# A change to a kernel

A Trainium2 kernel in Tile for eight cores. Each change is traced through the code before it is run; then its result is given, and at the end why.

## The inputs

From the reference program:

~~~python
kernel_name = 'mk_seq_preln_d1_jaxref_r8_f338ad'
_drawn_inputs = setup_float32
def setup_float32(seed: int=0):
    np.random.seed(seed)
    _w = jnp.asarray
    def _L0_attn_setup():
        import jax, jax.numpy as jnp
        import numpy as np
        B, S, E, H, D = (4, 256, 128, 16, 64)
        def _large_negative_number(dtype):
            return jnp.asarray(-0.7 * jnp.finfo(dtype).max, dtype=dtype)
        key = jax.random.key(0)
        k1, k2, k3 = jax.random.split(key, 3)
        x = jax.random.normal(k1, (B, S, E), dtype=jnp.float32)
        qkv_w = jax.random.normal(k2, (E, H, 3 * D), dtype=jnp.float32) * (1.0 / np.sqrt(E))
        qkv_b = jnp.zeros((H, 3 * D), dtype=jnp.float32)
        out_w = jax.random.normal(k3, (H, D, E), dtype=jnp.float32) * (1.0 / np.sqrt(H * D))
        out_b = jnp.zeros((E,), dtype=jnp.float32)
        return {'x': x, 'qkv_w': qkv_w, 'qkv_b': qkv_b, 'out_w': out_w, 'out_b': out_b}
    _L0_attn_in = _L0_attn_setup()
    def _L0_ffn_setup():
        import jax, jax.numpy as jnp
        import numpy as np
        TOP_K = 2
        def _ffn(x, gw, uw, dw):
            return jax.nn.silu(x @ gw.T) * (x @ uw.T) @ dw.T
        key = jax.random.key(0)
        ks = jax.random.split(key, 8)
        w = lambda k, shape: jax.random.normal(k, shape, jnp.float32) * 0.02
        return dict(x=jax.random.normal(ks[0], (4, 256, 128), jnp.float32), gate_w=w(ks[1], (8, 128)), expert_gate=w(ks[2], (8, 352, 128)), expert_up=w(ks[3], (8, 352, 128)), expert_down=w(ks[4], (8, 128, 352)), shared_gate=w(ks[5], (352, 128)), shared_up=w(ks[6], (352, 128)), shared_down=w(ks[7], (128, 352)))
    _L0_ffn_in = _L0_ffn_setup()
    _d = {'L0_attn_x': _L0_attn_in['x'], 'L0_attn_qkv_w': _L0_attn_in['qkv_w'], 'L0_attn_qkv_b': _L0_attn_in['qkv_b'], 'L0_attn_out_w': _L0_attn_in['out_w'], 'L0_attn_out_b': _L0_attn_in['out_b'], 'L0_ffn_gate_w': _L0_ffn_in['gate_w'], 'L0_ffn_expert_gate': _L0_ffn_in['expert_gate'], 'L0_ffn_expert_up': _L0_ffn_in['expert_up'], 'L0_ffn_expert_down': _L0_ffn_in['expert_down'], 'L0_ffn_shared_gate': _L0_ffn_in['shared_gate'], 'L0_ffn_shared_up': _L0_ffn_in['shared_up'], 'L0_ffn_shared_down': _L0_ffn_in['shared_down']}
    _x0 = _d['L0_attn_x']
    _d['L0_attn_x'] = jax.random.normal(jax.random.fold_in(jax.random.key(0), 1), (1, 2048, 128), dtype=_x0.dtype)
    del _x0
    return _d
def setup_float32(seed=0):
    import zlib
    import numpy as np
    out = dict(_drawn_inputs(seed))
    spreads = {'L0_attn_qkv_b': (0.0, 0.1), 'L0_attn_out_b': (0.0, 0.1)}
    factors = {'L0_ffn_gate_w': 8.0,
     'L0_ffn_expert_gate': 8.0,
     'L0_ffn_expert_up': 8.0,
     'L0_ffn_expert_down': 8.0,
     'L0_ffn_shared_gate': 5.962,
     'L0_ffn_shared_up': 5.923,
     'L0_ffn_shared_down': 5.963}
    for name, (base, spread) in spreads.items():
        noise = np.random.default_rng([zlib.crc32(name.encode()), seed]).standard_normal(out[name].shape)
        drawn = base * np.exp(spread * noise) if base else spread * noise
        out[name] = jnp.asarray(drawn.astype(out[name].dtype))
    for name, factor in factors.items():
        out[name] = (out[name] * factor).astype(out[name].dtype)
    return out
def setup_inputs():
    return {k: jnp.asarray(v).astype(jnp.bfloat16) for k, v in setup_float32(0).items()}
~~~

## The kernel

This version passes the check below. Parts that the changes do not touch are left out, as marked.

~~~python
from contextlib import ExitStack
from concourse import mybir
import concourse.bass as bass
BF = mybir.dt.bfloat16
HF = mybir.dt.float16
F32 = mybir.dt.float32
U32 = mybir.dt.uint32
ACT = mybir.ActivationFunctionType
ALU = mybir.AluOpType
ET = mybir.EngineType
W8 = ("core_a", "core_b", "hbm")
GRP = [list(range(8))]
RC_LO, RC_HI = 1e-30, 1e30
PR = {"early": 1, "gE": -0.49, "sA": -7.82, "kq1": 0.44, "slip": 0.17, "age": 1.03, "S": -1.43, "E": -2.64, "PV": -0.84, "fin": -0.94, "proj": -0.87, "own": -1.38, "unit": -0.45, "unitL": -4.56, "we": -0.67, "gw": 0.81, "ws": 2.14, "f0": -1.04, "f1": 0.0, "f2": -1.12, "g2": 7.17, "up": -0.01, "gA": 2.25, "hA": -6.25, "dA": -0.18, "gB": 0.14, "uB": 1.41, "L": 2.58, "C": -5.77, "out": 4.93, "y": -5.66, "ok": 1.33}
PX = {"e82": 4.69, "gateA0": 4.45, "out1": 1.33, "up3": 1.41, "proj0": -2.03, "fin2": -3.43, "PV32": 3.41, "up4": 1.62, "weights0": 0.69, "unit3": -0.84, "upB4": -3.44, "unit2": -3.39, "gating0": 0.3, "fin6": -1.08, "ffn1": -0.37, "fin4": 1.25, "gateL1": 1.71, "ffn2": 0.68, "up5": 2.03, "PV34": 1.34, "PV16": 0.79, "proj2": 2.21, "PV4": -0.25, "PV18": 1.31, "upB5": 2.41, "fin3": -2.68, "weights1": -0.57, "PV31": 0.37, "xw3": 0.55, "PV8": 0.06, "PV11": 3.35, "gateB1": 1.07, "xw0": -0.41, "out0": -2.58, "fin1": -0.19, "xw1": -1.04, "fin5": 1.29, "kq10": -1.48, "PV6": 2.89, "PV15": -0.84, "PV27": -0.47, "up1": -1.06, "ok1": -0.22, "upB2": 0.21, "gateB2": 0.83, "proj3": -0.2, "S0": -0.01, "upB1": -0.51, "PV0": 1.4, "ffn0": -0.23, "PV17": 0.55, "PV23": 0.02, "PV12": -0.44, "PV25": -0.71, "gateB0": 1.0, "PV5": 0.5, "proj5": 0.09, "PV14": 1.77, "v01": 0.78, "gating1": -0.38, "proj8": 0.4, "unit4": -0.25, "x2b1": -0.83, "gateL0": -0.08, "ok2": -0.21, "proj6": 0.36, "gateE0": 0.2, "PV22": 0.57, "PV13": 0.63, "PV35": -1.55, "e81": -0.13, "siluL0": -0.03, "PV30": -0.02, "up6": -0.01, "gating2": -0.8, "PV3": -0.6, "PV33": -0.23, "fin7": -0.17, "siluL1": -0.4, "PV2": 0.5, "fin0": 0.47, "combine0": -0.46, "siluA0": -0.04, "PV1": -0.97, "PV21": 0.04, "PV29": -0.41, "y1": -0.21, "PV26": 0.42, "gate_w0": 0.16, "PV10": -0.54, "up2": 0.1, "x2b0": 0.13, "v00": 0.55, "unit0": -0.18}
NT = (128, 96, 32)
def input_shard_spec():
    return {
        "L0_ffn_expert_gate": (W8, None, None),
        "L0_ffn_expert_up": (W8, None, None),
        "L0_ffn_expert_down": (W8, None, None),
    }
def kernel(tc, ins, outs):
# ... lines 24 to 27 left out
    V, A, PE, GP, SP = nc.vector, nc.scalar, nc.tensor, nc.gpsimd, nc.sync
    C_ = st.enter_context(tc.sbuf_pool(name="const", bufs=1))
# ... lines 30 to 33 left out
    xnT = C_.tile([128, 2048], HF, name="xnT0")
    xnTc = [None] + [C_.tile([128, 8, 64], HF, name=f"xnT{c}") for c in (1, 2, 3)]
    recv = [C_.tile([128, 8, n], HF, name=f"recv{k}") for k, n in enumerate(NT)]
    wall = C_.tile([128, 8, 1152], BF, name="wall")
    flr = C_.tile([32, 8, 2], BF, name="flr")
    fin = [C_.tile([n, 8, 128], BF, name=f"fin{k}") for k, n in enumerate(NT)]
# ... lines 40 to 42 left out
    x0 = C_.tile([128, 4, 128], BF, name="x0")
    xsrc = x[0, 0:512, :].rearrange("(t p) e -> p t e", p=128)
    wqkv = C_.tile([128, 3, 2, 64], BF, name="wqkv")
    bqn = C_.tile([3, 2, 64], BF, name="bqn")
    xo1 = C_.tile([64, 1, 128], BF, name="xo1")
    xo23 = C_.tile([128, 1, 128], BF, name="xo23")
# ... lines 49 to 61 left out
    for nm, pre in (("e", "L0_ffn_expert_"), ("s", "L0_ffn_shared_")):
        for k, w in enumerate(("gate", "up")):
            src = ins[pre + w]
            src = src[0, :, :] if nm == "e" else src[:, :]
            t = C_.tile([88, 4, 128], BF, name=f"nat_{nm}{w}")
# ... lines 67 to 71 left out
        t = C_.tile([128, 352], BF, name=f"nat_{nm}down")
# ... lines 73 to 75 left out
    wo = C_.tile([128, 8, 128], BF, name="wo")
# ... lines 77 to 79 left out
    gwn = C_.tile([8, 128], BF, name="gwn")
    SP.dma_start(out=gwn[:], in_=ins["L0_ffn_gate_w"][:, :])
    obb = C_.tile([1, 128], BF, name="obb")
    SP.dma_start(out=obb[:], in_=ins["L0_attn_out_b"][:].unsqueeze(0))
    xo = C_.tile([128, 3, 128], BF, name="xo")
    for k, lo, q0, w in ((0, 0, 0, 64), (0, 64, 512, 64), (1, 0, 1024, 64), (1, 64, 1536, 32), (2, 0, 1792, 32)):
        SP.dma_start(out=xo[lo:lo + w, k, :], in_=own(pidS, q0, w))
    warm = C_.tile([128, 512], BF, name="warm")
    V.memset(warm[:], 0.0)
    idh = C_.tile([128, 128], HF, name="idh")
    idb = C_.tile([128, 128], BF, name="idb")
    eps = C_.tile([128, 1], F32, name="eps")
    V.memset(eps[:], 1e-5)
    idf = C_.tile([128, 128], F32, name="idf")
    GP.memset(idf[:], 0.0)
    GP.affine_select(out=idf[:], in_=idf[:], pattern=[[-1, 128]], compare_op=ALU.not_equal, fill=1.0, base=0,
                     channel_multiplier=1)
    GP.tensor_copy(out=idh[:], in_=idf[:])
    GP.tensor_copy(out=idb[:], in_=idf[:])
    VA = C_.tile([128, 16, 2, 65], HF, name="VA")
    GP.memset(VA[:, :, :, 64:65], 1.0)
    mhalf = C_.tile([128, 1], F32, name="mhalf")
    GP.memset(mhalf[:], -0.5)
    ones1 = C_.tile([1, 128], BF, name="ones1")
    GP.memset(ones1[:], 1.0)
    wsh = C_.tile([128, 1152], BF, name="wsh")
    wmine = C_.tile([128, 1152], BF, name="wmine")
# ... lines 107 to 109 left out
    iot = C_.tile([128, 8], F32, name="iot")
    GP.iota(iot[:], pattern=[[1, 8]], base=0, channel_multiplier=0, allow_small_or_imprecise_dtypes=True)
    iotL = C_.tile([128, 2], F32, name="iotL")
# ... lines 113 to 115 left out
    id4 = C_.tile([128, 32], BF, name="id4")
    for q in range(4):
        GP.tensor_copy(out=id4[32 * q:32 * q + 32, :], in_=idb[32 * q:32 * q + 32, 32 * q:32 * q + 32])
    okc = C_.tile([128, 4], F32, name="okc")
    GP.memset(okc[:], 1.0)
    onesf = C_.tile([128, 32], F32, name="onesf")
    GP.memset(onesf[:], 1.0)
    cvec = C_.tile([128, 8], F32, name="cvec")
# ... lines 124 to 126 left out
    cc = cstack.enter_context(tc.collective(
        replica_groups=GRP,
        shared_outs=[t[:] for t in (*xnTc[1:], *recv, wall, flr, *fin)], sems=13))
    sems = list(cc.sems)
    nsem = [0]
    def bcast(dst, src, **kw):
        k = nsem[0]
        nsem[0] += 1
        n = cc.remote_dma_broadcast_einops(dst, src, remote_sem=sems[k], **kw)
        cc.wait_inc(sems[k], n, acquire=[dst])
    wps = psM.tile([128, 512], F32, name="wps", tag="acc1", bufs=1)
    def warmup(n, w=128):
        for i in range(n):
            PE.matmul(wps[:, 0:w], lhsT=warm[:, 0:128], rhs=warm[:, 0:w], start=True, stop=True)
    def stats(src, mv, i, n=128):
        sts = Wk.tile([128, 6], F32, name="sts", bufs=4)
        V.bn_stats(out=sts[0:n, :], in_=src)
        V.bn_aggr(out=mv[0:n, i, :], in_=sts[0:n, :])
    def rstd_act(mv, rs, nt, n=128):
        lnv = Wk.tile([128, 4], F32, name="lnv", bufs=4)
        A.activation(out=lnv[0:n, 0:nt], in_=mv[0:n, 0:nt, 1], func=ACT.Ln, bias=eps[0:n, :])
        A.activation(out=rs[0:n, 0:nt], in_=lnv[0:n, 0:nt], func=ACT.Exp, scale=-0.5)
    def norm(eng, dst, src, mv, rs, i, n=128):
        eng.tensor_scalar(out=dst, in0=src, scalar1=mv[0:n, i, 0:1], scalar2=rs[0:n, i:i + 1], op0=ALU.subtract,
                          op1=ALU.mult)
    QT = C_.tile([128, 2048], HF, name="QT")
    KT = C_.tile([128, 2048], HF, name="KT")
    bq = C_.tile([128, 3], F32, name="bq")
    wq = [wqkv[:, k, :, :].rearrange("p h d -> p (h d)") for k in range(3)]
    mv0 = C_.tile([128, 4, 2], F32, name="mv0")
    rs0 = C_.tile([128, 4], F32, name="rs0")
    mvo = C_.tile([128, 2, 2], F32, name="mvo")
    V.memset(mvo[:], 1.0)
    rso = C_.tile([128, 2], F32, name="rso")
    xn0 = C_.tile([128, 4, 128], HF, name="xn0")
    warmup(9, 512)
    stsx = [C_.tile([128, 6], F32, name=f"stsx{t}") for t in range(4)]
    def stats2(t):
        for i in (t, t + 1):
            V.bn_stats(out=stsx[i][:], in_=x0[:, i, :])
        for i in (t, t + 1):
            V.bn_aggr(out=mv0[:, i, :], in_=stsx[i][:])
# ... lines 169 to 172 left out
    xno = C_.tile([128, 2, 128], HF, name="xno")
    xto = C_.tile([128, 2, 128], HF, name="xto")
    tps = [psM.tile([128, 2, 128], HF, name="tp", tag=f"misc{i}", bufs=1) for i in range(2)]
    tpb = psM.tile([128, 3], BF, name="tpb", tag="acc0", bufs=1)
    kps = [psS.tile([128, 1024], F32, name="kq", tag=f"s{i}", bufs=1) for i in range(2)]
    def norm_T(i):
        for t in (2 * i, 2 * i + 1):
            norm(V, xn0[:, t, :], x0[:, t, :], mv0, rs0, t)
        for t in range(2):
            PE.transpose(tps[i][:, t, :], xn0[:, 2 * i + t, :], idh[:])
    def copy_T(i):
        A.copy(out=xnT[:, 256 * i:256 * i + 256], in_=tps[i][:].rearrange("p a b -> p (a b)"))
    def kq():
        cols = slice(0, 256)
        for k in (1, 0):
            PE.matmul(kps[1 - k][:, 0:256], lhsT=wq[k], rhs=xnT[:, cols], start=True, stop=True)
    def own_T(i):
        n = 64 if i == 0 else 128
        tp = psM.tile([128, 128], HF, name="tpo", tag="acc0", bufs=1)
        PE.transpose(tp[:, 0:n], xno[0:n, i, :], idh[0:n, 0:n])
        V.tensor_copy(out=xto[:, i, 0:n], in_=tp[:, 0:n])
        for j, c in enumerate((1,) if i == 0 else (2, 3)):
            bcast(xnTc[c][:], xto[:, i, 64 * j:64 * j + 64], repeat="R p f -> S p R f")
# ... lines 196 to 198 left out
    lno = C_.tile([64, 1], F32, name="lno")
# ... lines 200 to 205 left out
    V.tensor_copy(out=bq[:], in_=tpb[:])
    norm(V, xno[0:64, 0, :], xo1[:, 0, :], mvo, rso, 0, 64)
    V.tensor_scalar_add(out=KT[:, 0:256], in0=kps[0][:, 0:256], scalar1=bq[:, 1:2])
# ... lines 209 to 213 left out
    def warm_py(n):
        for i in range(n):
            PE.matmul(state["py"][:, 3, :], lhsT=warm[:, 0:128], rhs=warm[:, 0:128], start=False, stop=False,
                      skip_group_check=True)
    class Scheduler:
        LAT = 0.18
        def __init__(self, free, ev):
            self.free, self.ev, self.procs = dict(free), dict(ev), []
            self.ring = {"misc": [13.8, 15.0], "s": [0.0, 0.0]}
            self.mode, self.dma, self.count = 128, 18.0, {}
        def spawn(self, gen, t=0.0, eng=None, off=0.0):
            nm = gen.__name__[2:]
            self.count[nm] = self.count.get(nm, -1) + 1
            p = dict(gen=gen, t=t, eng=eng, off=off, px=PX.get(f"{nm}{self.count[nm]}", 0.0))
            self.now = (t, eng)
            try:
                p["seg"] = next(gen)
                self.procs.append(p)
            except StopIteration:
                pass
# ... lines 234 to 265 left out
        def run(self):
            while self.procs:
                cand = []
                for p in self.procs:
                    r = self.start(p)
                    if r is not None:
                        off = p["seg"][3].get("off", p["off"]) + p["px"]
                        cand.append((r[0] + off - r[2], r[0], r[1], len(cand), p, r[3]))
# ... lines 274 to 278 left out
                _, _, _, k = p["seg"]
                if eng == "PE" and state["py"] is not None:
                    warm_py(int((t - self.free[eng] - 0.1) / 0.066 * 0.8))
                end = t + cost
# ... lines 283 to 285 left out
                if "acq" in k:
                    ring, hold = k["acq"]
                    _, hold[ring] = min((z, i) for i, z in enumerate(self.ring[ring]) if z is not None)
                    self.ring[ring][hold[ring]] = None
                if "rel" in k:
                    ring, hold = k["rel"]
                    self.ring[ring][hold[ring]] = end
                if "dma" in k:
                    self.dma = max(self.dma, end + 0.35) + k["dma"]
                    self.ev[k["sets"]] = (self.dma + 0.9, "DMA")
                elif "sets" in k:
# ... lines 297 to 306 left out
        def child(self, gen, off=0.0):
            t, e = self.now
            self.spawn(gen, t, e, off)
            self.now = (t, e)
    def seg(eng, cost, *deps, **k):
        return eng, cost, deps, k
    mm = lambda cols: cols / 1950.0
    psv = lambda n: (62 + n) / 960.0
    sc = Scheduler({"PE": 14.7, "ACT": 15.0, "DVE": 14.85, "POOL": 15.1, "SP": 20.0},
                   {"K0a": (14.68, "DVE"), "Q0a": (14.75, "ACT"), "xnT1": (15.0, "ACT"), "AG1": (16.9, "DMA"),
                    "xo23": (16.5, "DMA"), "we": (18.0, "DMA"), "ws": (20.0, "DMA"),
                    "misc_w": (22.0, "DMA")})
    hm_eng = lambda: GP if sc.eng == "POOL" else V
    def ev_copy(out, in_):
        if sc.eng == "ACT":
            A.copy(out=out, in_=in_)
        else:
            V.tensor_copy(out=out, in_=in_)
    xchunk = lambda c: xnTc[c][:].rearrange("p r j -> p (r j)")
    cs = lambda c: slice(512 * c, 512 * c + 512)
    def p_kq1(k):
        h = {}
        yield seg("PE", mm(256), "xnT1", acq=("misc", h))
        ps = psM.tile([128, 512], F32, name="kq1", tag=f"misc{h['misc']}", bufs=1)
        PE.matmul(ps[:, 0:256], lhsT=wq[k], rhs=xnT[:, 256:512], start=True, stop=True)
        yield seg("EV", psv(256), rel=("misc", h), sets=f"{'QK'[k]}0b")
        if sc.eng == "ACT":
            A.activation(out=(QT, KT)[k][:, 256:512], in_=ps[:, 0:256], func=ACT.Identity, bias=bq[:, k:k + 1])
        else:
            V.tensor_scalar_add(out=(QT, KT)[k][:, 256:512], in0=ps[:, 0:256], scalar1=bq[:, k:k + 1])
    def p_v0(i):
        h = {}
        yield seg("PE", mm(256), *(["xnT1"] if i else []), acq=("misc", h))
        ps = psM.tile([128, 4, 2, 64], F32, name="pv", tag=f"misc{h['misc']}", bufs=1)
        for t in range(2):
            PE.matmul(ps[:, t, :, :], lhsT=xnT[:, 256 * i + 128 * t:256 * i + 128 * t + 128], rhs=wq[2], start=True,
                      stop=True)
        yield seg("DVE", psv(256), rel=("misc", h), sets=f"V0{'ab'[i]}")
        V.tensor_copy(out=VA[:, 2 * i:2 * i + 2, :, 0:64], in_=ps[:, 0:2])
    def p_proj(c, k):
        h = {}
        yield seg("PE", mm(512), f"AG{c}", acq=("misc", h))
        ps = psM.tile([128, 512], F32, name="pk", tag=f"misc{h['misc']}", bufs=1)
        if k < 2:
            PE.matmul(ps[:], lhsT=wq[k], rhs=xchunk(c), start=True, stop=True)
        else:
            for i in range(4):
                PE.matmul(ps[:, 128 * i:128 * i + 128], lhsT=xchunk(c)[:, 128 * i:128 * i + 128], rhs=wq[2], start=True,
                          stop=True)
        yield seg("EV", psv(512), rel=("misc", h), sets=f"{'QKV'[k]}{c}")
        if k < 2 and sc.eng == "ACT":
            A.activation(out=(QT, KT)[k][:, cs(c)], in_=ps[:], func=ACT.Identity, bias=bq[:, k:k + 1])
# ... lines 359 to 362 left out
    def p_own23():
        yield seg("DVE", 0.2, "xo23")
        sts = Wk.tile([128, 6], F32, name="sts", bufs=4)
        V.bn_stats(out=sts[:], in_=xo23[:, 0, :])
        yield seg("DVE", 0.08)
        V.bn_aggr(out=mvo[:, 1, :], in_=sts[:])
        yield seg("DVE", 0.07)
        ve = C_.tile([128, 1], F32, name="veo")
        V.tensor_scalar_add(out=ve[:], in0=mvo[:, 1, 1:2], scalar1=1e-5)
        yield seg("POOL", 0.5)
        GP.tensor_tensor(out=rso[:, 1:2], in0=ve[:], in1=mhalf[:], op=ALU.pow)
        yield seg("DVE", 0.25)
        norm(V, xno[:, 1, :], xo23[:, 0, :], mvo, rso, 1)
        h = {}
        yield seg("PE", mm(128), acq=("misc", h))
        tp = psM.tile([128, 128], HF, name="tpo", tag=f"misc{h['misc']}", bufs=1)
        PE.transpose(tp[:], xno[:, 1, :], idh[:])
        yield seg("DVE", 0.13, rel=("misc", h))
        V.tensor_copy(out=xto[:, 1, :], in_=tp[:])
        for c in (2, 3):
            yield seg("POOL", 0.06, dma=0.37, sets=f"AG{c}")
            bcast(xnTc[c][:], xto[:, 1, 64 * (c - 2):64 * (c - 2) + 64], repeat="R p f -> S p R f")
    groups = []
    for m in range(8):
# ... lines 387 to 392 left out
        gl = [dict(m=m, segs=[(h, kb + i, 0, 256, 512 * h + 256 * i) for h in range(2) for i in range(2)], lo=0, hi=1024,
                   mask=False) for kb in range(0, kq, 2)]
        gl.insert(max(0, len(gl) - 1) if m in (2, 4, 6) else 0, tri)
        gl[-1]["last"] = True
        groups += gl
    accs = [[] for _ in range(8)]
    Pp = st_ps.enter_context(tc.sbuf_pool(name="P", bufs=6))
    NG = len(groups)
    kv = lambda nm, kb: (f"{nm}0a" if kb < 2 else f"{nm}0b") if kb < 4 else f"{nm}{kb // 4}"
    def p_S():
        for i, g in enumerate(groups):
# ... lines 404 to 408 left out
            s = psS.tile([128, 1024], F32, name="s", tag=f"s{g['h']['s']}", bufs=1)
# ... lines 410 to 417 left out
    def p_exp(i, g, s):
        lo, hi = g["lo"], g["hi"]
        deps = [("PV", i - 6)] if i >= 6 else []
        yield seg("ACT", 0.051 + (hi - lo) / 1200, *deps, rel=("s", g["h"]), off=PR["E"], sets=("E", i))
        p = Pp.tile([128, 1024], BF, name="p")
        A.activation(out=p[:, lo:hi], in_=s[:, lo:hi], func=ACT.Exp, scale=0.125)
        g["p"] = p
        if g["mask"]:
            yield seg("POOL", 0.71, off=PR["E"], sets=("P", i))
            for o in (128, 384):
                ap = p[:, 128:896].rearrange("p (h q) -> p h q", h=2)[:, :, o - 128:o]
                GP.affine_select(out=ap, in_=ap, pattern=[[0, 2], [1, 128]], compare_op=ALU.is_ge, fill=0.0, base=0,
                                 channel_multiplier=-1)
    def p_PV(i, g):
# ... lines 432 to 437 left out
        for (t, h, kb, o) in todo:
            for r in range(2):
                first = len(accs[m]) == r
                if first:
                    accs[m].append(psM.tile([128, 2, 2, 65], F32, name=f"acc{m}_{r}", tag=f"acc{r}", bufs=1))
# ... lines 443 to 447 left out
    rcA = C_.tile([128, 8, 4], F32, name="rcA")
    Ons = {}
    def p_fin(m):
        yield seg("DVE", 0.34)
        a0 = Wk.tile([128, 2, 2, 65], F32, name="a0")
        flat = lambda z: z[:].rearrange("p a b c -> p (a b c)")
        V.tensor_copy(out=flat(a0), in_=flat(accs[m][0]))
        yield seg("DVE", 0.34, sets=("fin", m))
        a1 = Wk.tile([128, 2, 2, 65], F32, name="a1")
        V.tensor_tensor(out=flat(a1), in0=flat(accs[m][1]), in1=flat(a0), op=ALU.add)
        yield seg("DVE", 0.1)
        V.reciprocal(out=rcA[:, m, :], in_=a1[:, :, :, 64].rearrange("p a b -> p (a b)"))
        yield seg("DVE", 0.335, sets=("On", m))
        On = Wk.tile([128, 2, 128], HF, name="On", bufs=8)
        V.tensor_tensor(out=On[:].rearrange("p t (h d) -> p (t h) d", h=2),
                        in0=a1[:, :, :, 0:64].rearrange("p t h d -> p (t h) d"),
                        in1=rcA[:, m, :].unsqueeze(2).to_broadcast([128, 4, 64]), op=ALU.mult)
        Ons[m] = On
    UNITS = [((0, 1), 0, 0, 64), ((2, 3), 0, 64, 64), ((4, 5), 1, 0, 64), ((6,), 1, 64, 32), ((7,), 2, 0, 32)]
    def p_unit(u):
# ... lines 468 to 472 left out
        tp = psM.tile([128, 4, 128], HF, name="otp", tag=f"misc{h['misc']}", bufs=1)
        for t in range(nt):
            PE.transpose(tp[:, t, :], Ons[ms[t // 2]][:, t % 2, :], idh[:])
        yield seg("DVE", 0.07 + 0.00064 * 128 * nt, rel=("misc", h), off=off)
        snd = Wk.tile([128, 8 * w], HF, name=f"snd{w}")
        V.tensor_scalar_add(out=snd[:], in0=tp[:, 0:nt, :].rearrange("p a b -> p (a b)"), scalar1=bq[:, 2:3])
        yield seg("POOL", 0.06, dma=0.37, sets=f"A2A{u}", off=off)
        bcast(recv[k][:, :, lo:lo + w], snd[:].rearrange("p (s f) -> p s f", s=8), rearrange="R p S f -> S p R f")
    gwT = C_.tile([128, 8], F32, name="gwT")
    def p_gate_w():
        h = {}
        yield seg("PE", mm(64), "misc_w", acq=("misc", h))
        ps = psM.tile([128, 8], BF, name="gtp", tag=f"misc{h['misc']}", bufs=1)
        PE.transpose(ps[:], gwn[:], idb[0:8, 0:8])
        yield seg("DVE", 0.07, rel=("misc", h), sets="gwT")
        V.tensor_copy(out=gwT[:], in_=ps[:])
    def p_weights(nm, dst):
        for k in range(2):
            h = {}
            yield seg("PE", mm(352), "w" + nm, acq=("misc", h))
            ps = psM.tile([128, 4, 88], BF, name="wtp", tag=f"misc{h['misc']}", bufs=1)
            for b in range(4):
                PE.transpose(ps[:, b, :], nat[nm, k][:, b, :], idb[0:88, 0:88])
            yield seg("DVE", 0.3, rel=("misc", h))
            V.tensor_copy(out=dst[:, 384 * k:384 * k + 352], in_=ps[:].rearrange("p b f -> p (b f)"))
        h = {}
        yield seg("PE", mm(384), acq=("misc", h))
        ps2 = psM.tile([128, 3, 128], BF, name="wtp2", tag=f"misc{h['misc']}", bufs=1)
        for b in range(3):
            n = 128 if b < 2 else 96
            PE.transpose(ps2[0:n, b, :], nat[nm, 2][:, 128 * b:128 * b + n], idb[:])
        yield seg("DVE", 0.35, rel=("misc", h), sets="W" + nm)
        V.tensor_copy(out=dst[:, 768:1024], in_=ps2[:, 0:2, :].rearrange("p a b -> p (a b)"))
        V.tensor_copy(out=dst[0:96, 1024:1152], in_=ps2[0:96, 2, :])
        if nm == "e":
            yield seg("POOL", 0.06, "AG3", dma=6.6, sets="wall")
            bcast(wall[:], wmine[:], repeat="R p f -> S p R f")
    S_ = [dict() for _ in range(3)]
    OFF = (PR["f0"], PR["f1"], PR["f2"])
    def p_ffn(k):
# ... lines 513 to 517 left out
        ps = psM.tile([128, 128], F32, name="op", tag=f"misc{h['misc']}", bufs=1)
# ... lines 519 to 523 left out
        sts = C_.tile([128, 6], F32, name=f"sty{k}")
        V.bn_stats(out=sts[0:n, :], in_=ps[0:n, :])
        yield seg("DVE", 0.08, off=off)
        mv = C_.tile([128, 1, 2], F32, name=f"mvy{k}")
        V.bn_aggr(out=mv[0:n, 0, :], in_=sts[0:n, :])
        yield seg("DVE", 0.07, off=off)
        rs = C_.tile([128, 1], F32, name=f"rsy{k}")
        ve = C_.tile([128, 1], F32, name=f"vey{k}")
        V.tensor_scalar_add(out=ve[0:n, :], in0=mv[0:n, 0, 1:2], scalar1=1e-5)
        yield seg("POOL", 0.5, off=off)
        GP.tensor_tensor(out=rs[0:n, :], in0=ve[0:n, :], in1=mhalf[0:n, :], op=ALU.pow)
        yield seg("DVE", 0.25, off=off)
        x2f = C_.tile([128, 128], F32, name=f"x2f{k}")
        norm(V, x2f[0:n, :], ps[0:n, :], mv, rs, 0, n)
        sc.child(p_y(k, ps, h))
        if k < 2:
# ... lines 540 to 542 left out
        tp = psM.tile([128, 128], F32, name="x2t", tag=f"misc{h2['misc']}", bufs=1)
        PE.transpose(tp[:, 0:n], x2f[0:n, :], idf[0:n, 0:n])
        yield seg("DVE", psv(n), off=off, sets=f"xTb{k}")
        xTf = C_.tile([128, 128], F32, name=f"xTf{k}")
        xTb = C_.tile([128, 128], BF, name=f"xTb{k}")
        V.tensor_copy(out=xTb[:, 0:n], in_=tp[:, 0:n])
        S_[k].update(xTf=xTf, xTb=xTb)
        sc.child(p_ok(k, rs), PR["ok"])
        if k < 2:
            yield seg("DVE", psv(n), rel=("misc", h2), off=off)
            V.tensor_copy(out=xTf[:, 0:n], in_=tp[:, 0:n])
        else:
            yield seg("ACT", 0.16, rel=("misc", h2), off=off)
            A.copy(out=xTf[:].rearrange("p (a b) -> p a b", a=4), in_=tp[:, 0:n].unsqueeze(1).to_broadcast([128, 4, n]))
        sc.child(p_gating(k), PR["g2"] if k == 2 else OFF[k])
    def p_ok(k, rs):
        n = NT[k]
        yield seg("DVE", 0.07, sets=f"ok{k}")
        V.tensor_scalar(out=okc[0:n, k:k + 1], in0=rs[0:n, :], scalar1=0.0, scalar2=None, op0=ALU.is_gt)
        if k < 2:
            return
        rc = rcA[:].rearrange("p a b -> p (a b)")
        t1 = C_.tile([128, 32], F32, name="okt")
        t2 = C_.tile([128, 32], F32, name="oku")
        yield seg("DVE", 0.1)
        V.tensor_scalar(out=t1[:], in0=rc, scalar1=RC_LO, scalar2=None, op0=ALU.is_ge)
        yield seg("DVE", 0.1)
        V.scalar_tensor_tensor(out=t2[:], in0=rc, scalar=RC_HI, in1=t1[:], op0=ALU.is_le, op1=ALU.mult,
                               accum_out=okc[:, 3:4])
        h = {}
        yield seg("PE", 0.1, "ok0", "ok1", acq=("misc", h))
        ps = psM.tile([32, 4], F32, name="okp", tag=f"misc{h['misc']}", bufs=1)
        PE.matmul(ps[:], lhsT=onesf[:], rhs=okc[:], start=True, stop=True)
        tot = C_.tile([32, 2], F32, name="okn")
        t3 = C_.tile([32, 4], F32, name="okv")
        yield seg("DVE", 0.1, rel=("misc", h))
        V.tensor_scalar(out=t3[:], in0=ps[:], scalar1=1.0, scalar2=None, op0=ALU.mult, op1=ALU.add,
                        accum_out=tot[:, 0:1])
        yield seg("DVE", 0.1)
        bad = C_.tile([32, 2], BF, name="bad")
        V.tensor_scalar(out=bad[:], in0=tot[:, 0:1].to_broadcast([32, 2]), scalar1=float(128 * 35), scalar2=None,
                        op0=ALU.not_equal)
        yield seg("POOL", 0.06, dma=0.02, sets="flr")
        bcast(flr[:], bad[:], repeat="R p f -> S p R f")
        yield seg("DVE", 0.1, "flr")
        V.tensor_reduce(out=flag[:], in_=flr[0:1, :, 0], op=ALU.max, axis=mybir.AxisListType.X)
    flag = C_.tile([1, 1], U32, name="flag")
    def p_y(k, ps, h):
        n = NT[k]
        yield seg("DVE" if k == 0 else "ACT", 0.17, rel=("misc", h), off=PR["y"])
        y = C_.tile([128, 128], F32, name=f"y{k}")
        if k == 0:
            V.tensor_copy(out=y[0:n, :], in_=ps[0:n, :])
        else:
            A.copy(out=y[0:n, :], in_=ps[0:n, :])
        S_[k].update(y=y)
    def p_x2b(k, x2f):
        n = NT[k]
        yield seg("POOL", 0.25, sets=f"x2b{k}")
        x2b = C_.tile([128, 128], BF, name=f"x2b{k}")
        GP.tensor_copy(out=x2b[0:n, :], in_=x2f[0:n, :])
        S_[k].update(x2b=x2b)
    def p_gating(k):
        n = NT[k] if k < 2 else 128
        m = 8 if k < 2 else 2
        io = (iot if k < 2 else iotL)[0:n]
        Tg = lambda nm, f, dt=F32: C_.tile([128, f], dt, name=f"{nm}{k}")
        h = {}
        yield seg("PE", 0.06, "gwT", acq=("misc", h))
        ps = psM.tile([128, 8], F32, name="lg", tag=f"misc{h['misc']}", bufs=1)
        PE.matmul(ps[0:n, :], lhsT=S_[k]["xTf"][:, 0:n], rhs=gwT[:], start=True, stop=True)
        lg, m8, dm, ix, ixf = Tg("lgs", 8), Tg("m8", 8), Tg("dm", 8), Tg("ix", 8, U32), Tg("ixf", 2)
        yield seg("DVE", 0.073, rel=("misc", h))
        V.tensor_copy(out=lg[0:n], in_=ps[0:n])
        yield seg("DVE", 0.077)
        V.max(out=m8[0:n], in_=lg[0:n])
        yield seg("DVE", 0.133 + 0.08)
        V.tensor_scalar(out=dm[0:n], in0=m8[0:n], scalar1=m8[0:n, 0:1], scalar2=None, op0=ALU.subtract)
        V.max_index(out=ix[0:n], in_max=m8[0:n], in_values=lg[0:n])
        e8 = Tg("e8", 8)
        sc.child(p_e8(k, n, dm, e8), OFF[k])
        yield seg("DVE", 0.07)
        V.tensor_copy(out=ixf[0:n], in_=ix[0:n, 0:2])
        yield seg("DVE", 0.133)
        oh = Tg("oh", m)
        V.tensor_scalar(out=oh[0:n], in0=io, scalar1=ixf[0:n, 1:2], scalar2=None, op0=ALU.is_equal)
        d, dd, rd = Tg("d", 1), Tg("dd", 8), Tg("rd", 1)
        wa, wb, wc = Tg("wa", m), Tg("wb", m), Tg("wc", m, F32 if k == 2 else BF)
        yield seg("DVE", 0.08 + 0.194, f"e8{k}")
        V.scalar_tensor_tensor(out=dd[0:n], in0=e8[0:n], scalar=1.0, in1=cvec[0:n], op0=ALU.mult, op1=ALU.mult,
                               accum_out=d[0:n])
        V.tensor_scalar(out=wa[0:n], in0=io, scalar1=ixf[0:n, 0:1], scalar2=e8[0:n, 0:1], op0=ALU.is_equal, op1=ALU.mult)
        yield seg("DVE", 0.075 + 0.138)
        V.reciprocal(out=rd[0:n], in_=d[0:n])
        V.scalar_tensor_tensor(out=wb[0:n], in0=oh[0:n], scalar=e8[0:n, 1:2], in1=wa[0:n], op0=ALU.mult, op1=ALU.add)
        yield seg("DVE", 0.133, sets=f"wc{k}")
        V.tensor_scalar_mul(out=wc[0:n], in0=wb[0:n], scalar1=rd[0:n])
        S_[k].update(wc=wc)
        if k == 2:
            return
        dg = C_.tile([128, 8, n], BF, name=f"dg{k}")
        S_[k].update(dg=dg)
        xw = C_.tile([128, 8, n], BF, name=f"xw{k}")
        S_[k].update(xw=xw)
        for i in range(2):
            h = {}
            j = slice(4 * i, 4 * i + 4)
            yield seg("HM", psv(4 * n), pool=1.65)
            hm_eng().tensor_tensor(out=dg[0:n, j], in0=idb[0:n, 0:n].unsqueeze(1).to_broadcast([n, 4, n]),
                                   in1=wc[0:n, j].unsqueeze(2).to_broadcast([n, 4, n]), op=ALU.mult)
            sc.child(p_xw(k, i, n), OFF[k])
    def p_xw(k, i, n):
        h = {}
        dg, xw = S_[k]["dg"], S_[k]["xw"]
        yield seg("PE", mm(4 * n), f"x2b{k}", acq=("misc", h))
        px = psM.tile([128, 4, n], F32, name="px", tag=f"misc{h['misc']}", bufs=1)
        PE.matmul(px[:], lhsT=S_[k]["x2b"][0:n, :], rhs=dg[0:n, 4 * i:4 * i + 4, :], start=True, stop=True)
        yield seg("EV", psv(4 * n), rel=("misc", h), sets=f"xw{k}{i}")
        ev_copy(out=xw[:, 4 * i:4 * i + 4, :], in_=px[:])
    def p_e8(k, n, dm, e8):
        if not state["silu"] and k < 2:
            yield seg("ACT", 0.1, sets=f"e8{k}")
            if not state["silu"]:
                A.activation(out=e8[0:n], in_=dm[0:n], func=ACT.Exp)
                return
        t, num, den = (C_.tile([128, 8], F32, name=f"{nm}{k}") for nm in ("th", "num", "den"))
        yield seg("ACT", 0.1, "silu")
        A.activation(out=t[0:n], in_=dm[0:n], func=ACT.Tanh, scale=0.5)
        yield seg("DVE", 0.146)
        V.tensor_scalar(out=den[0:n], in0=t[0:n], scalar1=-1.0, scalar2=1.0, op0=ALU.mult, op1=ALU.add)
        V.tensor_scalar_add(out=num[0:n], in0=t[0:n], scalar1=1.0)
        yield seg("DVE", 0.12)
        V.reciprocal(out=den[0:n], in_=den[0:n])
        yield seg("DVE", 0.077, sets=f"e8{k}")
        V.tensor_tensor(out=e8[0:n], in0=num[0:n], in1=den[0:n], op=ALU.mult)
    W = lambda e, lo, n: wsh[:, lo:lo + n] if e == 8 else wall[:, e, lo:lo + n]
    BL = [(e, b) for e in [8] + list(range(8)) for b in range(3)]
    BLL = [(8, b) for b in range(3)] + [(4 * j + q, b) for j in range(2) for b in range(3) for q in range(4)]
    US = C_.tile([128, 27, 128], BF, name="us")
    def wdeps(k, bl, xw):
        d = {"Ws"} if bl[0][0] == 8 else set()
        if bl[-1][0] < 8:
            d.add("wall")
            if xw:
                d |= {f"xw{k}{e // 4}" for e, b in bl if e < 8}
        return sorted(d | {f"xTb{k}"})
    def p_up(i0):
        bl = BL[i0:i0 + 4]
        h = {}
        yield seg("PE", mm(128 * len(bl)), *wdeps(0, bl, True), acq=("misc", h))
        pu = psM.tile([128, 4, 128], F32, name="pu", tag=f"misc{h['misc']}", bufs=1)
        for i, (e, b) in enumerate(bl):
            PE.matmul(pu[:, i, :], lhsT=W(e, 384 + 128 * b, 128), rhs=S_[0]["xTb"][:] if e == 8 else S_[0]["xw"][:, e, :],
                      start=True, stop=True)
        yield seg("EV", psv(128 * len(bl)), rel=("misc", h), sets=f"us{i0}")
        ev_copy(out=US[:, i0:i0 + len(bl), :], in_=pu[:, 0:len(bl), :])
    def p_table():
        yield seg("ACT", 1.283, ("E", NG - 1), sets="silu", off=-0.3)
        A.preload_act_table_set("silu_and_others")
        state["silu"] = True
    left = [27, 27, 27]
    def down(k, i0, h, m):
        n = NT[k]
        if state["py"] is None:
            state["py"] = psM.tile([128, 4, 128], F32, name="py", tag="acc0", bufs=1)
# ... lines 708 to 718 left out
    def p_gateA(i0):
# ... lines 720 to 723 left out
        g = psS.tile([128, 8, 128], F32, name="g", tag=f"s{hd['s']}", bufs=1)
        for i, (e, b) in enumerate(bl):
            PE.matmul(g[:, i, :], lhsT=W(e, 128 * b, 128), rhs=S_[0]["xTb"][:], start=True, stop=True)
        yield seg("ACT", 0.051 + m * 128 / 1200, "silu", rel=("s", hd))
        sl = Wk.tile([128, 8, 128], BF, name="sl", tag="sl", bufs=4)
        A.activation(out=sl[:, 0:m, :], in_=g[:, 0:m, :], func=ACT.Silu)
        yield seg("HM", (62 + m * 64) / 960, f"us{i0}", *([f"us{i0 + 4}"] if i0 + 4 < 27 else []), off=PR["hA"])
        h = Wk.tile([128, 8, 128], BF, name="h", tag="h", bufs=4)
        hm_eng().tensor_tensor(out=h[:, 0:m, :], in0=sl[:, 0:m, :], in1=US[:, i0:i0 + m, :], op=ALU.mult)
        yield seg("PE", mm(128 * m), ("fin", 7), *([] if i0 == 0 else ["py"]), off=PR["dA"], sets="py" if i0 == 0 else f"dA{i0}")
        down(0, i0, h, m)
    GA = C_.tile([128, 27, 128], BF, name="ga")
    def p_gateE(i0):
        bl = BL[i0:i0 + 4]
        m = len(bl)
        hd = {}
        yield seg("PE", mm(128 * m), *wdeps(0, bl, False), acq=("misc", hd))
        g = psM.tile([128, 4, 128], F32, name="gA", tag=f"misc{hd['misc']}", bufs=1)
        for i, (e, b) in enumerate(bl):
            PE.matmul(g[:, i, :], lhsT=W(e, 128 * b, 128), rhs=S_[0]["xTb"][:], start=True, stop=True)
        yield seg("EV", psv(128 * m), rel=("misc", hd), sets=f"ga{i0}")
        ev_copy(out=GA[:, i0:i0 + m, :], in_=g[:, 0:m, :])
    def p_siluA(i0):
        m = min(8, 27 - i0)
        yield seg("ACT", 0.093 + m * 128 / 1200, "silu", f"ga{i0}", *([f"ga{i0 + 4}"] if i0 + 4 < 27 else []),
                  off=PR["sA"])
        sl = Wk.tile([128, 8, 128], BF, name="sl", tag="sl", bufs=4)
        A.activation(out=sl[:, 0:m, :], in_=GA[:, i0:i0 + m, :], func=ACT.Silu)
        yield seg("HM", (62 + m * 64) / 960, f"us{i0}", *([f"us{i0 + 4}"] if i0 + 4 < 27 else []), off=PR["hA"])
        h = Wk.tile([128, 8, 128], BF, name="h", tag="h", bufs=4)
        hm_eng().tensor_tensor(out=h[:, 0:m, :], in0=sl[:, 0:m, :], in1=US[:, i0:i0 + m, :], op=ALU.mult)
        yield seg("PE", mm(128 * m), ("fin", 7), *([] if i0 == 0 else ["py"]), off=PR["dA"],
                  sets="py" if i0 == 0 else f"dA{i0}")
        down(0, i0, h, m)
    slB = C_.tile([128, 30, NT[1]], BF, name="slB")
    def p_gateB(i0):
# ... lines 760 to 763 left out
        g = psS.tile([128, 2, 512], F32, name="g", tag=f"s{hd['s']}", bufs=1)
        for i, (e, b) in enumerate(bl):
            PE.matmul(g[:, i // 5, n * (i % 5):n * (i % 5) + n], lhsT=W(e, 128 * b, 128), rhs=S_[1]["xTb"][:, 0:n],
                      start=True, stop=True)
        yield seg("ACT", 0.051 + n * len(bl) / 1200, "silu", rel=("s", hd), sets=f"slB{i0}")
        for q in range(2):
            k = min(5, len(bl) - 5 * q)
# ... lines 771 to 776 left out
    def p_upB(i0):
# ... lines 778 to 781 left out
        u = psM.tile([128, 5 * n], F32, name="uB", tag=f"misc{hd['misc']}", bufs=1)
# ... lines 783 to 786 left out
        h = Wk.tile([128, 5, n], BF, name="hB", tag="hB", bufs=6)
        hv = h[:, 0:m, :].rearrange("p a b -> p (a b)")
        sdep = f"slB{i0 // 10 * 10}"
        yield seg("EV", psv(m * n), sdep, rel=("misc", hd))
        if sc.eng == "ACT":
            us = Wk.tile([128, 5, n], BF, name="usB", tag="usB", bufs=6)
            uv = us[:, 0:m, :].rearrange("p a b -> p (a b)")
            A.copy(out=uv, in_=u[:, 0:n * m])
            yield seg("HM", (62 + m * n / 2) / 960)
            hm_eng().tensor_tensor(out=hv, in0=sl, in1=uv, op=ALU.mult)
        else:
            V.tensor_tensor(out=hv, in0=sl, in1=u[:, 0:n * m], op=ALU.mult)
        yield seg("PE", mm(128 * m), "py")
        down(1, i0, h, m)
    def p_gateL(i0):
# ... lines 802 to 806 left out
        g = psS.tile([128, 2, 512], F32, name="g", tag=f"s{hd['s']}", bufs=1)
# ... lines 808 to 810 left out
        sl = Wk.tile([128, 512], BF, name="slL")
# ... lines 812 to 815 left out
        h = Wk.tile([128, 16, n], BF, name="hL")
        hv = h[:, 0:m, :].rearrange("p a b -> p (a b)")
        yield seg("EV", psv(m * n), f"slL{i0}", rel=("s", hd), off=off)
        if sc.eng == "ACT":
            uL = Wk.tile([128, 512], BF, name="uL")
            A.copy(out=uL[:, 0:n * m], in_=g[:, 1, 0:n * m])
            yield seg("HM", (62 + m * n / 2) / 960, off=off)
            hm_eng().tensor_tensor(out=hv, in0=sl[:, 0:n * m], in1=uL[:, 0:n * m], op=ALU.mult)
        else:
            V.tensor_tensor(out=hv, in0=sl[:, 0:n * m], in1=g[:, 1, 0:n * m], op=ALU.mult)
        if i0 == 0:
            yield seg("PE", mm(768), "py", ("fin", 7), mode=32, off=off, sets="dL0")
            state["D"] = psM.tile([128, 2, 128], F32, name="D", tag="acc1", bufs=1)
# ... lines 829 to 842 left out
    def p_siluL(i0, m, g, sl):
        yield seg("ACT", 0.051 + m * 32 / 1200, "silu", sets=f"slL{i0}")
        A.activation(out=sl[:, 0:32 * m], in_=g[:, 0, 0:32 * m], func=ACT.Silu)
    def p_combine():
        n = NT[2]
        Ds = C_.tile([128, 2, 128], BF, name="Ds")
        D = state["D"]
        yield seg("DVE", 0.26, "wc2", sets="Ds1")
        wc = S_[2]["wc"]
        V.tensor_scalar_mul(out=Ds[:, 1, :], in0=D[:, 1, :], scalar1=wc[:, 1:2])
        yield seg("ACT", 0.25)
        A.activation(out=Ds[:, 0, :], in_=D[:, 0, :], func=ACT.Copy, scale=wc[:, 0:1])
        yield seg("PE", mm(256), "Ds1")
        for j in (1, 0):
# ... lines 857 to 859 left out
    def p_out(k):
        n = NT[k]
        yield seg("DVE", 0.2)
        o = C_.tile([128, 128], BF, name=f"o{k}")
        V.tensor_tensor(out=o[0:n, :], in0=state["py"][0:n, k, :], in1=S_[k]["y"][0:n, :], op=ALU.add)
        yield seg("POOL", 0.06, dma=0.74 * n / 128, sets=f"fin{k}")
        bcast(fin[k][:], o[0:n, :], repeat="R p f -> S p R f")
        for ms, kk, lo, w in UNITS:
            if kk == k:
                yield seg("SP", 0.6, f"fin{k}", dma=0.73 * w / 64, sets=f"out{ms[0]}")
                q0, nq = 256 * ms[0], 256 * len(ms)
                SP.dma_start(out=out[0, q0:q0 + nq, :].rearrange("(r j) e -> j r e", r=8), in_=fin[k][lo:lo + w, :, :])
# ... lines 872 to 903 left out
    sc.run()
    sched.__exit__(None, None, None)
    cstack.close()
    st_ps.close()
    def layer_norm(G, dst, src):
        sts = G.tile([128, 6], F32, name="fsts")
        mv = G.tile([128, 2], F32, name="fmv")
        ve = G.tile([128, 1], F32, name="fve")
        rs = G.tile([128, 1], F32, name="frs")
        V.bn_stats(out=sts[:], in_=src)
        V.bn_aggr(out=mv[:], in_=sts[:])
        V.tensor_scalar_add(out=ve[:], in0=mv[:, 1:2], scalar1=1e-5)
        GP.tensor_tensor(out=rs[:], in0=ve[:], in1=mhalf[:], op=ALU.pow)
        V.tensor_scalar(out=dst, in0=src, scalar1=mv[:, 0:1], scalar2=rs[:], op0=ALU.subtract, op1=ALU.mult)
    def safe_path(F, G, Q):
        xT = F.tile([128, 2048], F32, name="fxT")
        y = F.tile([128, 16, 128], F32, name="fy")
        ob = F.tile([128, 128], BF, name="fob")
        SP.dma_start(out=ob[:], in_=ins["L0_attn_out_b"][:].unsqueeze(0).to_broadcast([128, 128]))
        with tc.For_i(0, 16, 1) as t:
            xt = G.tile([128, 128], BF, name="fxt")
            SP.dma_start(out=xt[:], in_=x[0, bass.ds(t * 128, 128), :])
            xf = G.tile([128, 128], F32, name="fxf")
            V.tensor_copy(out=xf[:], in_=xt[:])
            xn = G.tile([128, 128], F32, name="fxn")
            layer_norm(G, xn[:], xf[:])
            tp = Q.tile([128, 128], F32, name="ftp", tag="m")
            PE.transpose(tp[:], xn[:], idf[:])
            V.tensor_copy(out=xT[:, bass.ds(t * 128, 128)], in_=tp[:])
            V.tensor_tensor(out=y[:, bass.ds(t, 1), :].rearrange("p o e -> p (o e)"), in0=xf[:], in1=ob[:], op=ALU.add)
        q2 = F.tile([64, 2, 2048], F32, name="fq")
        vv = F.tile([128, 16, 64], F32, name="fv")
        with tc.For_i(0, 16, 1) as h:
            w = G.tile([128, 192], BF, name="fw")
            SP.dma_start(out=w[:], in_=ins["L0_attn_qkv_w"][:, bass.ds(h, 1), :].rearrange("e o f -> e (o f)"))
            wf = G.tile([128, 192], F32, name="fwf")
            V.tensor_copy(out=wf[:], in_=w[:])
            b = G.tile([64, 2], BF, name="fb")
# ... lines 942 to 944 left out
            bf = G.tile([64, 2], F32, name="fbf")
            V.tensor_copy(out=bf[:], in_=b[:])
            bv = G.tile([128, 64], BF, name="fbv")
            SP.dma_start(out=bv[:], in_=ins["L0_attn_qkv_b"][bass.ds(h, 1), 128:192].to_broadcast([128, 64]))
            wob = G.tile([64, 128], BF, name="fwob")
            SP.dma_start(out=wob[:], in_=ins["L0_attn_out_w"][bass.ds(h, 1), :, :].rearrange("o d e -> (o d) e"))
            wof = G.tile([64, 128], F32, name="fwof")
            V.tensor_copy(out=wof[:], in_=wob[:])
            for k in range(2):
                for j in range(4):
                    p = Q.tile([64, 512], F32, name="fqp", tag="m")
                    PE.matmul(p[:], lhsT=wf[:, 64 * k:64 * k + 64], rhs=xT[:, 512 * j:512 * j + 512], start=True, stop=True)
                    V.tensor_scalar_add(out=q2[:, k, 512 * j:512 * j + 512], in0=p[:], scalar1=bf[:, k:k + 1])
            for j in range(16):
                p = Q.tile([128, 64], F32, name="fvp", tag="m")
                PE.matmul(p[:], lhsT=xT[:, 128 * j:128 * j + 128], rhs=wf[:, 128:192], start=True, stop=True)
                V.tensor_tensor(out=vv[:, j, :], in0=p[:], in1=bv[:], op=ALU.add)
            for t in range(16):
                nk = 128 * (t + 1)
                s = G.tile([128, 2048], F32, name="fs", bufs=1)
                for j in range(0, nk, 512):
                    m = min(512, nk - j)
                    p = Q.tile([128, 512], F32, name="fsp", tag="s", bufs=2)
# ... lines 968 to 971 left out
                mx = G.tile([128, 1], F32, name="fmx")
                V.tensor_reduce(out=mx[:], in_=s[:, 0:nk], op=ALU.max, axis=mybir.AxisListType.X)
                V.tensor_scalar_mul(out=mx[:], in0=mx[:], scalar1=-1.0)
                l = G.tile([128, 1], F32, name="fl")
                A.activation(out=s[:, 0:nk], in_=s[:, 0:nk], func=ACT.Exp, bias=mx[:], accum_out=l[:])
                o = Q.tile([128, 64], F32, name="fo", tag="o")
                for j in range(t + 1):
                    pt = Q.tile([128, 128], F32, name="fpt", tag="pt", bufs=2)
                    PE.transpose(pt[:], s[:, 128 * j:128 * j + 128], idf[:])
                    ptb = G.tile([128, 128], F32, name="fptb")
# ... lines 982 to 984 left out
                of = G.tile([128, 64], F32, name="fof")
                V.tensor_scalar_mul(out=of[:], in0=o[:], scalar1=l[:])
                ot = Q.tile([64, 128], F32, name="fot", tag="ot")
                PE.transpose(ot[:], of[:], idf[:])
                otf = G.tile([64, 128], F32, name="fotf")
                V.tensor_copy(out=otf[:], in_=ot[:])
                yp = Q.tile([128, 128], F32, name="fyp", tag="m")
                PE.matmul(yp[:], lhsT=otf[:], rhs=wof[:], start=True, stop=True)
                V.tensor_tensor(out=y[:, t, :], in0=yp[:], in1=y[:, t, :], op=ALU.add)
        with tc.For_i(0, 16, 1) as t:
            yt = G.tile([128, 128], F32, name="fyt")
            V.tensor_copy(out=yt[:], in_=y[:, bass.ds(t, 1), :].rearrange("p o e -> p (o e)"))
            xn = G.tile([128, 128], F32, name="fxn2")
            layer_norm(G, xn[:], yt[:])
            tp = Q.tile([128, 128], F32, name="ftp2", tag="m")
            PE.transpose(tp[:], xn[:], idf[:])
            xTf = G.tile([128, 128], F32, name="fxTf")
            xTb = G.tile([128, 128], BF, name="fxTb")
            V.tensor_copy(out=xTf[:], in_=tp[:])
            V.tensor_copy(out=xTb[:], in_=tp[:])
            lp = Q.tile([128, 8], F32, name="flp", tag="o")
            PE.matmul(lp[:], lhsT=xTf[:], rhs=gwT[:], start=True, stop=True)
            g8 = lambda nm, dt=F32, n=8: G.tile([128, n], dt, name=nm)
# ... lines 1008 to 1022 left out
            for e in [8] + list(range(8)):
                dn = Q.tile([128, 128], F32, name="fdn", tag="ot")
                for b in range(3):
                    gp = Q.tile([128, 2, 128], F32, name="fgp", tag="s", bufs=2)
                    for k in range(2):
                        PE.matmul(gp[:, k, :], lhsT=W(e, 384 * k + 128 * b, 128), rhs=xTb[:], start=True, stop=True)
                    sl = G.tile([128, 128], F32, name="fsl")
                    A.activation(out=sl[:], in_=gp[:, 0, :], func=ACT.Silu)
                    hh = G.tile([128, 128], BF, name="fhh")
# ... lines 1032 to 1035 left out
            oo = G.tile([128, 128], BF, name="foo")
# ... lines 1037 to 1045 left out
~~~

## The check

Each version is built for the chip and then run in the instruction-level simulator with its race detector on. The run must end, and the outputs must be finite and agree with the reference within bounds. A version can fail by a data race, a semaphore race, a deadlock, NaN or inf, wrong values, a read of memory that it has not written, or a refusal by the build. The simulator fills memory that was never written with NaN and refuses most reads of bytes that still belong to an earlier tile. Tile gives a tile its slot at its first write; tiles of one tag take their slots in the order in which the code first writes them, while other ready work may be reordered; a deadlock over slots is found when the kernel is built.

## Change 1, to the kernel above

~~~diff
--- before.py
+++ after.py
@@ -557,15 +557,15 @@
         sc.child(p_gating(k), PR["g2"] if k == 2 else OFF[k])
     def p_ok(k, rs):
         n = NT[k]
-        yield seg("DVE", 0.07, sets=f"ok{k}")
-        V.tensor_scalar(out=okc[0:n, k:k + 1], in0=rs[0:n, :], scalar1=0.0, scalar2=None, op0=ALU.is_gt)
+        yield seg("POOL", 0.2, sets=f"ok{k}")
+        GP.tensor_scalar(out=okc[0:n, k:k + 1], in0=rs[0:n, :], scalar1=0.0, scalar2=None, op0=ALU.is_gt)
         if k < 2:
             return
         rc = rcA[:].rearrange("p a b -> p (a b)")
         t1 = C_.tile([128, 32], F32, name="okt")
         t2 = C_.tile([128, 32], F32, name="oku")
-        yield seg("DVE", 0.1)
-        V.tensor_scalar(out=t1[:], in0=rc, scalar1=RC_LO, scalar2=None, op0=ALU.is_ge)
+        yield seg("POOL", 0.2)
+        GP.tensor_scalar(out=t1[:], in0=rc, scalar1=RC_LO, scalar2=None, op0=ALU.is_ge)
         yield seg("DVE", 0.1)
         V.scalar_tensor_tensor(out=t2[:], in0=rc, scalar=RC_HI, in1=t1[:], op0=ALU.is_le, op1=ALU.mult,
                                accum_out=okc[:, 3:4])
@@ -578,10 +578,10 @@
         yield seg("DVE", 0.1, rel=("misc", h))
         V.tensor_scalar(out=t3[:], in0=ps[:], scalar1=1.0, scalar2=None, op0=ALU.mult, op1=ALU.add,
                         accum_out=tot[:, 0:1])
-        yield seg("DVE", 0.1)
+        yield seg("POOL", 0.2)
         bad = C_.tile([32, 2], BF, name="bad")
-        V.tensor_scalar(out=bad[:], in0=tot[:, 0:1].to_broadcast([32, 2]), scalar1=float(128 * 35), scalar2=None,
-                        op0=ALU.not_equal)
+        GP.tensor_scalar(out=bad[:], in0=tot[:, 0:1].to_broadcast([32, 2]), scalar1=float(128 * 35), scalar2=None,
+                        op0=ALU.is_lt)
         yield seg("POOL", 0.06, dma=0.02, sets="flr")
         bcast(flr[:], bad[:], repeat="R p f -> S p R f")
         yield seg("DVE", 0.1, "flr")
@@ -611,14 +611,12 @@
         yield seg("PE", 0.06, "gwT", acq=("misc", h))
         ps = psM.tile([128, 8], F32, name="lg", tag=f"misc{h['misc']}", bufs=1)
         PE.matmul(ps[0:n, :], lhsT=S_[k]["xTf"][:, 0:n], rhs=gwT[:], start=True, stop=True)
-        lg, m8, dm, ix, ixf = Tg("lgs", 8), Tg("m8", 8), Tg("dm", 8), Tg("ix", 8, U32), Tg("ixf", 2)
-        yield seg("DVE", 0.073, rel=("misc", h))
-        V.tensor_copy(out=lg[0:n], in_=ps[0:n])
+        m8, dm, ix, ixf = Tg("m8", 8), Tg("dm", 8), Tg("ix", 8, U32), Tg("ixf", 2)
         yield seg("DVE", 0.077)
-        V.max(out=m8[0:n], in_=lg[0:n])
-        yield seg("DVE", 0.133 + 0.08)
+        V.max(out=m8[0:n], in_=ps[0:n])
+        yield seg("DVE", 0.133 + 0.08, rel=("misc", h))
         V.tensor_scalar(out=dm[0:n], in0=m8[0:n], scalar1=m8[0:n, 0:1], scalar2=None, op0=ALU.subtract)
-        V.max_index(out=ix[0:n], in_max=m8[0:n], in_values=lg[0:n])
+        V.max_index(out=ix[0:n], in_max=m8[0:n], in_values=ps[0:n])
         e8 = Tg("e8", 8)
         sc.child(p_e8(k, n, dm, e8), OFF[k])
         yield seg("DVE", 0.07)
@@ -665,16 +663,15 @@
             if not state["silu"]:
                 A.activation(out=e8[0:n], in_=dm[0:n], func=ACT.Exp)
                 return
-        t, num, den = (C_.tile([128, 8], F32, name=f"{nm}{k}") for nm in ("th", "num", "den"))
+        t, den = (C_.tile([128, 8], F32, name=f"{nm}{k}") for nm in ("th", "den"))
         yield seg("ACT", 0.1, "silu")
         A.activation(out=t[0:n], in_=dm[0:n], func=ACT.Tanh, scale=0.5)
-        yield seg("DVE", 0.146)
+        yield seg("DVE", 0.073)
         V.tensor_scalar(out=den[0:n], in0=t[0:n], scalar1=-1.0, scalar2=1.0, op0=ALU.mult, op1=ALU.add)
-        V.tensor_scalar_add(out=num[0:n], in0=t[0:n], scalar1=1.0)
-        yield seg("DVE", 0.12)
+        yield seg("DVE", 0.119)
         V.reciprocal(out=den[0:n], in_=den[0:n])
         yield seg("DVE", 0.077, sets=f"e8{k}")
-        V.tensor_tensor(out=e8[0:n], in0=num[0:n], in1=den[0:n], op=ALU.mult)
+        V.scalar_tensor_tensor(out=e8[0:n], in0=t[0:n], scalar=1.0, in1=den[0:n], op0=ALU.add, op1=ALU.mult)
     W = lambda e, lo, n: wsh[:, lo:lo + n] if e == 8 else wall[:, e, lo:lo + n]
     BL = [(e, b) for e in [8] + list(range(8)) for b in range(3)]
     BLL = [(8, b) for b in range(3)] + [(4 * j + q, b) for j in range(2) for b in range(3) for q in range(4)]
~~~

### Trace

1. The diff, hunk by hunk.
- `p_ok`, first hunk: the `is_gt` into `okc[0:n, k:k + 1]` and the `is_ge` into `t1` move from DVE to POOL segments (`GP.tensor_scalar`). Buffers: `rs`, `okc`, `rcA`, `t1`.
- `p_ok`, second hunk: `bad` moves to POOL, and `not_equal` becomes `is_lt` against 128*35 = 4480. Buffers: `tot`, `bad`; then the `flr` broadcast.
- `p_gating`: the copy `lg` goes; `V.max` and `V.max_index` read `ps` (one of tags misc0/misc1) directly; `rel` moves one segment later.
- `p_e8`: `num` goes; the product becomes `scalar_tensor_tensor` on `t` and `den`.

2. `GP.tensor_scalar(out=okc[0:n, k:k + 1], in0=rs[0:n, :]...)`. Is any operand in PSUM, which GpSimd cannot reach by the Trainium skill's PSUM page? `rs` is `C_.tile([128, 1], F32, name=f"rsy{k}")` and `okc` is a `C_` tile, both SBUF. For k = 0, 1, 2, n is 128, 96, 32. Rows above n hold 1.0 from `GP.memset(okc[:], 1.0)`. `rs` is written by `GP.tensor_tensor(out=rs[0:n, :]...)` in `p_ffn` before `sc.child(p_ok(k, rs)...)` is spawned, so it is written in program order, over exactly those n rows. Writer and reader both lie on POOL with equal partition ranges; Tile tracks the dependency besides.

3. `GP.tensor_scalar(out=t1[:], in0=rc...)`: `rc` is a [128, 32] view of SBUF `rcA`, written by DVE in `p_fin`. Are all eight m written when this is emitted? It runs only for k = 2, after `p_ffn(2)`, whose head is left out. The old DVE form sat at the same program point behind the same predecessor segment. A POOL segment could still come sooner or later in emission than the DVE one. UNITS shows that recv2 comes from the unit with `(7,)`, whose code reads `Ons[ms[t // 2]]`, and `Ons[7]` is set after rcA row 7. For lower m, the broadcasts of units 0 to 3 and the `accs` tags acc0/acc1 with bufs=1 are reused in m order: the acc tile of m+1 takes the slot after the reads of m in `p_fin`. The exact emission gates are in left-out lines of `p_PV` and `start`; the printed data chain to unit 4 runs through m = 7.

4. `t1` now crosses from POOL to DVE: the next segment's `V.scalar_tensor_tensor(... in1=t1[:] ... accum_out=okc[:, 3:4])`. It is one generator, so the write is emitted first; Tile supplies the cross-engine wait. Both inputs and output start at partition 0. The okc columns 0..2 come from POOL and 3 from DVE; the matmul segment has deps `"ok0", "ok1"`, and column 2 precedes it in the same generator. All four columns are therefore emitted before the `onesf` matmul reads `okc[:]`.

5. Does `is_lt` keep the flag right? On good data the columns sum to 128 + 128 + 128 + 128*32 = 128*35 = 4480, exact in fp32. 4480 < 4480 is false, so `bad` = 0, as with `not_equal`. Each term is a comparison result, 0 or 1, or a product of two such, or the 1.0 that the memset left in the rows above n; the sum cannot exceed 4480. A NaN in `rs` or `rc` gives a false comparison and lowers the sum, so it is not lost through `is_lt` on NaN. For every reachable total the two operators agree.

6. `bad` is now written by POOL and read by a broadcast issued on POOL. Could the transfer fetch before the write lands? The printed order is `GP.tensor_scalar(out=bad[:]...)`, then `bcast(flr[:], bad[:], ...)`. The skill's GPSIMD page warns that consecutive Pool instructions are no barrier between Q7 cores and that a wait on the completion semaphore is needed. Tile keeps the engine and its DMA queues as separate processors and places that wait from the tracked accesses of `bad`. `bad` is a tracked `C_` tile in BF [32, 2], fully written. The semaphore list is unchanged: 3 + 3 + 5 units take their shares through the same `bcast` calls, no call added.

7. `p_gating`: `V.max(out=m8[0:n], in_=ps[0:n])`. `ps` is [128, 8] F32 in PSUM, and VectorE may read PSUM. One PSUM input. `V.max_index(out=ix, in_max=m8, in_values=ps)` has one PSUM input and one SBUF input, and the PSUM page exempts that pair even with two. Rows 0:n are written by the matmul `ps[0:n, :]`; for k = 2, n = 128, with `xTf[:, 0:128]` filled by the four-fold `A.copy`. The values equal the old fp32 copy bit for bit, so the index match still finds the maxima.

8. Does the later `rel` break slot order? The read of `ps` in `V.max` lies in the unreleased segment, and `V.max_index` follows the yield that carries `rel=("misc", h)`. The printed `run` sets `self.ring[ring][hold[ring]] = end` at the pick of that segment; the code after its yield, as in every other process, belongs to that pick (the advancing lines are left out). No `ps` read follows a further yield, so no later tile of that tag is first written, in code order, before the last read. Between acquisition and release only DVE segments without events or another `acq` stand, so the longer hold cannot form a ring cycle here. The name `lg` has no other use in the printed function.

9. `p_e8`: t = tanh(dm/2), den = 1/(1 − t). New e8 = (t + 1) * den = e^dm, the same as num * den. `t` is not overwritten, `den` is reciprocated in place as before, all SBUF, F32, partition 0. With dm ≤ 0, t lies in [-1, 0], so 1 − t ≥ 1 and no inf arises.

10. Can shifted model times break `p_e8`'s early branch? If `state["silu"]` turns true between its two tests, the first segment has already set `e8{k}`, and the `dd` read could be emitted before e8 is written. That needs `p_table` picked just inside the window of k = 0 or 1. Step 8 moves the spawn about 0.07 earlier, away from a later table load; the POOL moves shift DVE load slightly. The picks depend on left-out lines of `start` and `run`, so the window remains possible but not shown.

11. Weighing: each altered operand is legal for its engine, values agree, and slots close. The riskiest new access is the direct `ps` read by `V.max_index`, closed by `rel` on that very segment. What remains is the schedule shift of step 10 and builder acceptance of comparisons on Pool. The forecast is a pass.

Verdict before the run: it passes the check (chance of passing: 82 in 100).

### Result

The version passed the check.

## Why change 1 passed

A near version was refused by the build:

~~~text
AssertionError: tensor_scalar on nc.gpsimd: op0=not_equal and op1=bypass must each be one of bypass, add, subtract, mult, max, min, is_equal, is_gt, is_ge, is_le, is_lt, the Pool engine's TENSOR_SCALAR op set (neuron-cc: NCC_IXCG966 "Instruction engine check failed (Pool)"; a bit-vector op pair is a Vector-engine-only form there, NCC_IBIR766). not_equal and the bit-vector ops run on nc.vector.tensor_scalar; divide, pow, mod and abs_max on neither engine's tensor_scalar
~~~

From that version to this one (the hunks that bear on the fault; one other is left out):

~~~diff
--- before.py
+++ after.py
@@ -582,5 +582,5 @@
         bad = C_.tile([32, 2], BF, name="bad")
         GP.tensor_scalar(out=bad[:], in0=tot[:, 0:1].to_broadcast([32, 2]), scalar1=float(128 * 35), scalar2=None,
-                        op0=ALU.not_equal)
+                        op0=ALU.is_lt)
         yield seg("POOL", 0.06, dma=0.02, sets="flr")
         bcast(flr[:], bad[:], repeat="R p f -> S p R f")
@@ -625,5 +625,5 @@
         oh = Tg("oh", m)
         V.tensor_scalar(out=oh[0:n], in0=io, scalar1=ixf[0:n, 1:2], scalar2=None, op0=ALU.is_equal)
-        d, dd = Tg("d", 1), Tg("dd", 8)
+        d, dd, rd = Tg("d", 1), Tg("dd", 8), Tg("rd", 1)
         wa, wb, wc = Tg("wa", m), Tg("wb", m), Tg("wc", m, F32 if k == 2 else BF)
         yield seg("DVE", 0.08 + 0.194, f"e8{k}")
@@ -631,8 +631,9 @@
                                accum_out=d[0:n])
         V.tensor_scalar(out=wa[0:n], in0=io, scalar1=ixf[0:n, 0:1], scalar2=e8[0:n, 0:1], op0=ALU.is_equal, op1=ALU.mult)
-        yield seg("DVE", 0.138)
+        yield seg("DVE", 0.075 + 0.138)
+        V.reciprocal(out=rd[0:n], in_=d[0:n])
         V.scalar_tensor_tensor(out=wb[0:n], in0=oh[0:n], scalar=e8[0:n, 1:2], in1=wa[0:n], op0=ALU.mult, op1=ALU.add)
         yield seg("DVE", 0.133, sets=f"wc{k}")
-        V.tensor_scalar(out=wc[0:n], in0=wb[0:n], scalar1=d[0:n], scalar2=None, op0=ALU.divide)
+        V.tensor_scalar_mul(out=wc[0:n], in0=wb[0:n], scalar1=rd[0:n])
         S_[k].update(wc=wc)
         if k == 2:
~~~

The place most easily broken was the move of three `tensor_scalar` comparisons to `GP`. The near version moved the `bad` test to `GP` with `op0=ALU.not_equal`, and the build stopped: "op0=not_equal and op1=bypass must each be one of bypass, add, ... is_lt, the Pool engine's TENSOR_SCALAR op set". The rule comes from the message. In the passing version `op0=ALU.is_lt` keeps that line legal, and the other two moved lines use `is_gt` and `is_ge`, both in the list. In the kernel before the change, `not_equal` stood on `V.tensor_scalar`, which the message allows.

The swap keeps the meaning: each term of `tot` is 0 or 1 or a sum of such, at most 128*3 + 128*32 = 4480 = 128*35, so a total other than 4480 is a smaller one.

The message adds that divide runs "on neither engine's tensor_scalar". The second printed hunk adds the tile `rd`, and the third replaces `op0=ALU.divide` by `V.reciprocal` into `rd` and `V.tensor_scalar_mul`. The message shown reports only the `not_equal` instruction, so a refusal of that divide is likely by the rule but was not run.

On a chip. No chip run of this version is shown, and a pass in the simulator leaves that open.

The trace in hindsight. The forecast was right, but the deciding check, the Pool operation set, was never made: step 2 tested memory only, step 5 only values, and step 11 said "each altered operand is legal" while leaving "builder acceptance of comparisons on Pool" open. Step 5's sum of 4480 is correct. Step 6 is false in "3 + 3 + 5 units": the printed calls are 3 for `xnTc`, 5 units, `wall`, `flr` and 3 `fin`, 13 in all, matching `sems=13`. Steps 3 and 10 rested on left-out lines of `p_PV`, `start` and `run`, step 8 on `run`. The result settles the doubt over Pool comparisons; step 10's window did not show in this run.

To carry over. When a `tensor_scalar` moves from `nc.vector` to `nc.gpsimd`, check each of its ops against the Pool set in the message, which has `is_lt` but not `not_equal`, and check that a replacement op agrees on every value the operand can take.
